# A change to a kernel

A Trainium2 kernel in raw Bass. Each change is traced through the code before it is run; then its result is given, and at the end why.

## The inputs

From the reference program:

~~~python
kernel_name = 'mk_cond_resid_d4_seqx_r4_03d825'
~~~

The reference program's inputs, by name, type and shape:

~~~text
x: float32 [64, 64, 512]
itok_B_1_198: int32 [64]
itok_B_0_7: int32 [64]
itok_B_0_6: int32 [64]
itok_B_0_3: int32 [64]
L0_cond_weights: float32 [200, 64, 64]
L1_cond_weights: float32 [8, 64, 64]
L2_cond_W: float32 [512, 512]
L2_cond_A: float32 [8, 16, 512]
L2_cond_Bm: float32 [8, 512, 16]
L2_cond_scalings: float32 [8]
L3_cond_W_base: float32 [512, 512]
L3_cond_Wt: float32 [512, 512]
L3_cond_A: float32 [4, 16, 512]
L3_cond_B_w: float32 [4, 512, 16]
L3_cond_Wp: float32 [512, 512]
L3_cond_scaling: float32 [4]
~~~

## The kernel

This version passes the check below.

~~~python
from contextlib import ExitStack
import concourse.bass as bass
from concourse import mybir
F32 = mybir.dt.float32
F32R = mybir.dt.float32r
I32 = mybir.dt.int32
ALU = mybir.AluOpType
ACT = mybir.ActivationFunctionType
ET = mybir.EngineType
NP = 32
KC = 4
NX = 4
NS = 4
NTA = 4
NV = 8
NM = 4
NY = 4
NO = 3
NU = 2
WARM = 4
QB = 4
A3T, A2T, B2T, B3T, A2N = 0, 256, 768, 1280, 1536
WA_COLS = 2048
ID, MB, AM, SC2, SC3 = 0, 128, 130, 138, 139
CC_COLS = 140
def build(nc, xT, wa, cc, w2, wbt, wt, wpt, w0t, w1, ivec, ireg, out):
    vd = nc.dram_tensor("v_table", (384, 512), F32).ap()
    with ExitStack() as ctx:
        def sb(name, shape, dt=F32):
            return ctx.enter_context(nc.sbuf_tensor(name, shape, dt))
        X = sb("X", [128, NX, 2, KC, 128])
        XS = sb("XS", [128, NS, KC, 256], F32R)
        FH = sb("FH", [128, KC, 512], F32R)
        FL = sb("FL", [128, KC, 512], F32R)
        TA2 = sb("TA2", [128, 8, 8, 16], F32R)
        TA3 = sb("TA3", [128, 8, 4, 8, 16], F32R)
        TAP = sb("TAP", [128, NTA, 8, 64], F32R)
        VP = sb("VP", [128, NV, 512], F32R)
        G3S = VP[:, :, :].rearrange("p (k h) n -> p k h n", h=2)
        W0G = sb("W0G", [128, 2 * QB, 64])
        BD0 = sb("BD0", [128, 2 * QB, 128])
        BD1 = sb("BD1", [128, 2 * QB, 128])
        W1I = sb("W1I", [128, 8, 64])
        MS = sb("MS", [128, NM, 2, 128], F32R)
        YS = sb("YS", [128, NY, 2, 512], F32R)
        W2S = YS
        OUT = sb("OUT", [128, NO, 2, 512])
        WPT = OUT[:, 0:2, :, :].rearrange("p a b n -> p (a b) n")
        B2S = sb("B2S", [128, KC, 2, 128], F32R)
        CU = sb("CU", [128, NU, 256])
        DU = sb("DU", [128, NU, 256])
        UU = sb("UU", [128, NU, 128])
        US = sb("US", [128, NU, 2, 128], F32R)
        WA = sb("WA", [128, WA_COLS])
        CC = sb("CC", [128, CC_COLS])
        W2 = sb("W2", [128, KC, 512])
        G3 = sb("G3", [128, KC, 512])
        WT = sb("WT", [128, KC, 512])
        W1R = sb("W1R", [128, 8, 64])
        PT = sb("PT", [128, KC, 64])
        IDR = sb("IDR", [128, 64], F32R)
        AMS = sb("AMS", [128, 8])
        BDM = W1R[:, :, :].rearrange("p a n -> p (a n)")
        BDS = sb("BDS", [128, 2, 512], F32R)
        A2S = sb("A2S", [128, 2, 512], F32R)
        B3S = sb("B3S", [128, KC, 2, 64], F32R)
        WPS = TA3[:, :, :, :, :].rearrange("p a e c r -> p (a e c r)").rearrange(
            "p (k h n) -> p k h n", k=KC, h=2)
        PTS = VP[:, 6, :].rearrange("p (k h n) -> p k h n", k=KC, h=2)
        BS = VP[:, 7, :]
        T3 = sb("T3", [128, 2, 512])
        V2S = sb("V2S", [128, 2, 512], F32R)
        V3S = sb("V3S", [64, 2, 512], F32R)
        IV = sb("IV", [128, 66], I32)
        IX = sb("IX", [128, 64], I32)
        IR = sb("IR", [1, 192], I32)
        bank = {n: ctx.enter_context(nc.psum_tensor(n, [128, 512], F32))
                for n in ("Y0", "Y1", "Y2", "Z0", "Z1", "U0", "U1", "M")}
        PTB, BASEB, BPB = bank["U0"], bank["U0"], bank["M"]
        V3B, V2B = bank["U1"], bank["Y2"]
        A3B = [bank[n] for n in ("M", "Z1", "U1", "Z0")]
        FB = [bank[n] for n in ("Y0", "Y1", "Z0", "Z1")]
        def sem(name):
            return ctx.enter_context(nc.semaphore(name))
        done = {e: sem(f"s_{e}") for e in ("pe", "act", "dve", "pool")}
        place = {e: {} for e in done}
        steps = {e: [] for e in done}
        s_in = {n: sem(f"s_{n}") for n in ("ix", "cc", "wa", "wt", "wpt", "w1")}
        s_w2 = [sem(f"s_w2{k}") for k in range(KC)]
        s_wbt = [sem(f"s_wbt{k}") for k in range(KC)]
        s_x = [sem(f"s_x{i}") for i in range(NX)]
        s_o = [sem(f"s_o{i}") for i in range(NO)]
        s_v = [sem(f"s_v{i}") for i in range(NV)]
        s_g = [sem(f"s_g{i}") for i in range(2)]
        s_vt = sem("s_vt")
        def step(e, name, fn):
            steps[e].append(fn)
            place[e][name] = len(steps[e])
        def after(eng, e, *name):
            eng.wait_ge(done[e], place[e][name])
        def prod(eng, o, pairs):
            for n, (l, r) in enumerate(pairs):
                last = eng.matmul(o, l, r, start=(n == 0), stop=(n == len(pairs) - 1))
            return last
        def twice(ap, n=64):
            return ap.rearrange("p (o n) -> p o n", o=1).broadcast_to([128, 2, n])
        def wa_k(at, n, k):
            return WA[:, at + n * k:at + n * (k + 1)]
        def pe_warm(eng):
            after(eng, "pool", "zero")
            z = BD0[:, 0:4, :].rearrange("p a n -> p (a n)")
            for _ in range(WARM):
                last = eng.matmul(bank["Y2"][:, 0:256], BD0[:, 0, :], z[:, 0:256], start=True, stop=True)
            return last
        def pe_f(k, l, r):
            def f(eng):
                if (l, r) == (0, 0):
                    after(eng, "act", "w2h", k)
                    after(eng, "dve" if k == 0 else "act", "g3h", k)
                elif r:
                    after(eng, "dve" if k == 0 else "pool", "g3l", k)
                else:
                    after(eng, "pool" if k == 0 else "dve", "w2l", k)
                for c in range(KC):
                    t = slice(128 * c, 128 * c + 128)
                    last = eng.matmul(FB[c][:, :], W2S[:, k, l, t], G3S[:, k, r, :],
                                      start=(k == 0 and l + r == 0), stop=(k == KC - 1 and r == 1))
                return last
            return f
        def pe_v2(eng):
            after(eng, "dve", "b2l")
            return prod(eng, V2B[:, :], [(B2S[:, k, l, :], G3S[:, k, r, :])
                                         for k in range(KC) for l, r in ((0, 0), (0, 1), (1, 0))])
        def pe_pt(eng):
            eng.wait_ge(s_in["wt"], 16)
            for c in range(KC):
                last = prod(eng, PTB[:, 128 * c:128 * c + 128],
                            [(WT[:, k, 128 * c:128 * c + 128], twice(wa_k(A3T, 64, k))) for k in range(KC)])
            return last
        def pe_v3(eng):
            after(eng, "dve", "b3l")
            for k in range(KC):
                after(eng, "dve", "wpl", k)
                for r in range(2):
                    last = eng.matmul(V3B[:, :], B3S[:, k, :, :].rearrange("p h n -> p (h n)"), WPS[:, k, r, :],
                                      start=(k + r == 0), stop=(k + r == KC))
            return last
        def pe_bp(eng):
            after(eng, "act", "pt")
            return prod(eng, BPB[:, 0:128], [(wa_k(B2T, 128, k), twice(PT[:, k, :])) for k in range(KC)])
        def pe_base(eng):
            after(eng, "act", "pt")
            after(eng, "dve", "ptl")
            for k in range(KC):
                for r in range(2):
                    last = eng.matmul(BASEB[:, :], PTS[:, k, :, :].rearrange("p h n -> p (h n)"), W2S[:, k, r, :],
                                      start=(k + r == 0), stop=(k + r == KC))
            return last
        def pe_a3(k):
            def f(eng):
                after(eng, "act", "bsh")
                after(eng, "dve", "bsl")
                after(eng, "dve", "idr")
                after(eng, "dve", "a2nl")
                after(eng, "dve", "bdl")
                if k == 1:
                    after(eng, "dve", "fl", 3)
                if k == 2:
                    after(eng, "dve", "v3d")
                if k == 3:
                    after(eng, "dve", "fl", 2)
                t = slice(128 * k, 128 * k + 128)
                repeat = IDR[:, :].rearrange("p (o n) -> p o n", o=1).broadcast_to([128, 8, 64])
                return prod(eng, A3B[k][:, :], [(BS[:, t], repeat)] +
                            [(A2S[:, l, t], BDS[:, r, :]) for l, r in ((0, 0), (0, 1), (1, 0))])
            return f
        def pe_m(i):
            def f(eng):
                after(eng, "pool", "bd", i // QB)
                if i == 0:
                    after(eng, "dve", "a3l", 0)
                else:
                    after(eng, "dve", "ml", i - 1)
                s = i % (2 * QB)
                return eng.matmul(bank["M"][:, 0:128], BD0[:, s, :], BD1[:, s, :], start=True, stop=True)
            return f
        def pe_lr1(i):
            def f(eng):
                after(eng, "dve", "xl", i)
                after(eng, "dve", "tap", i)
                if i == 0:
                    after(eng, "dve", "bsd")
                elif i == 1:
                    after(eng, "dve", "a3l", 2)
                else:
                    after(eng, "dve", "du", i - 2)
                return prod(eng, bank[f"U{i % 2}"][:, 0:256],
                            [(TAP[:, i % NTA, 2 * k:2 * k + 2, :].rearrange("p h n -> p (h n)"),
                              XS[:, i % NS, k, :]) for k in range(KC)])
            return f
        def pe_main(i):
            def f(eng):
                after(eng, "dve", "xl", i)
                if i < 3:
                    after(eng, "dve", "fl", 3)
                    after(eng, "dve", "v2l")
                else:
                    after(eng, "dve", "yl", i - 3)
                o, s = bank[f"Y{i % 3}"][:, :], i % NS
                for k in range(KC):
                    hi, lo = XS[:, s, k, 0:128], XS[:, s, k, 128:256]
                    eng.matmul(o, hi, FH[:, k, :], start=(k == 0), stop=False)
                    eng.matmul(o, hi, FL[:, k, :], start=False, stop=False)
                    last = eng.matmul(o, lo, FH[:, k, :], start=False, stop=False)
                return last
            return f
        def pe_lr2(i):
            def f(eng):
                o = bank[f"Y{i % 3}"][:, :]
                after(eng, "dve", "ul", i)
                eng.wait_ge(s_v[i % NV], 16 * (i // NV + 1))
                eng.matmul(o, US[:, i % NU, 0, :], VP[:, i % NV, :], start=False, stop=False)
                return eng.matmul(o, US[:, i % NU, 1, :], VP[:, i % NV, :], start=False, stop=True)
            return f
        def pe_left(i):
            def f(eng):
                after(eng, "dve", "yl", i)
                after(eng, "dve", "ml", i)
                if i < 2:
                    after(eng, "dve", "a3l", 3)
                if i >= 2:
                    after(eng, "act", "out", i - 2)
                m, y = MS[:, i % NM, :, :], YS[:, i % NY, :, :]
                return prod(eng, bank[f"Z{i % 2}"][:, :],
                            [(m[:, 0, :], y[:, 0, :]), (m[:, 0, :], y[:, 1, :]), (m[:, 1, :], y[:, 0, :])])
            return f
        def act_copy(out_, in_, *waits):
            def f(eng):
                for w in waits:
                    w(eng)
                return eng.activation(out_, in_, ACT.Copy)
            return f
        def w_step(e, *name):
            return lambda eng: after(eng, e, *name)
        def w_sem(s, v):
            return lambda eng: eng.wait_ge(s, v)
        def act_vh(dst, src, scale, *waits):
            def f(eng):
                for w in waits:
                    w(eng)
                return eng.activation(dst, src, ACT.Copy, scale=scale)
            return f
        def act_xh(i):
            def f(eng):
                g = i // 2
                eng.wait_ge(s_x[g % NX], 16 * (g // NX + 1))
                if i >= NS:
                    after(eng, "pe", "main", i - NS)
                    after(eng, "pe", "lr1", i - NS)
                return eng.activation(XS[:, i % NS, :, 0:128], X[:, g % NX, i % 2, :, :], ACT.Copy)
            return f
        def act_cu(i):
            def f(eng):
                after(eng, "pe", "lr1", i)
                if i >= NU:
                    after(eng, "dve", "du", i - NU)
                u = bank[f"U{i % 2}"]
                eng.activation(CU[0:64, i % NU, :], u[64:128, 0:256], ACT.Copy)
                return eng.activation(CU[64:128, i % NU, :], u[0:64, 0:256], ACT.Copy)
            return f
        def act_uh(i):
            def f(eng):
                after(eng, "dve", "uu", i)
                if i >= NU:
                    after(eng, "pe", "lr2", i - NU)
                for b in range(2):
                    c = slice(64 * b, 64 * b + 64)
                    last = eng.activation(US[:, i % NU, 0, c], UU[:, i % NU, c], ACT.Copy,
                                          scale=CC[:, MB + b:MB + b + 1])
                return last
            return f
        def act_mh(i):
            def f(eng):
                after(eng, "pe", "m", i)
                if i >= NM:
                    after(eng, "pe", "left", i - NM)
                return eng.activation(MS[:, i % NM, 0, :], bank["M"][:, 0:128], ACT.Copy)
            return f
        def act_yh(i):
            def f(eng):
                after(eng, "pe", "lr2", i)
                if i >= NY:
                    after(eng, "pe", "left", i - NY)
                return eng.activation(YS[:, i % NY, 0, :], bank[f"Y{i % 3}"][:, :], ACT.Copy)
            return f
        def act_out(i):
            def f(eng):
                g = i // 2
                after(eng, "pe", "left", i)
                if g >= NO:
                    eng.wait_ge(s_o[g % NO], 16 * (g // NO))
                return eng.activation(OUT[:, g % NO, i % 2, :], bank[f"Z{i % 2}"][:, :], ACT.Copy)
            return f
        def f32(ap):
            return ap.bitcast(F32)
        def minus(dst, src, high, *waits):
            def f(eng):
                for w in waits:
                    w(eng)
                return eng.tensor_tensor(dst, src, f32(high), ALU.subtract)
            return f
        def plus_identity(t, s, k):
            def f(eng):
                eng.wait_ge(s_in["cc"], 16)
                eng.wait_ge(s, 16)
                d = t[:, k, 128 * k:128 * k + 128]
                return eng.tensor_tensor(d, d, CC[:, ID:ID + 128], ALU.add)
            return f
        def dve_idx(eng):
            eng.wait_ge(s_in["ix"], 32)
            eng.tensor_scalar(IX[:, 0:32], IV[:, 0:32], 64.0, None, ALU.mult)
            return eng.tensor_scalar(IX[:, 32:64], IV[:, 32:64], 16.0, None, ALU.mult)
        def dve_idx2(eng):
            after(eng, "dve", "idx")
            for j in range(2):
                t = IX[:, 32 * j:32 * j + 32]
                last = eng.tensor_tensor(t, t, IV[:, 64 + j:65 + j].broadcast_to([128, 32]), ALU.add)
            return last
        def dve_w1(eng):
            eng.wait_ge(s_in["w1"], 32)
            eng.wait_ge(s_in["cc"], 16)
            for h in range(2):
                p = slice(64 * h, 64 * h + 64)
                last = eng.tensor_tensor(W1I[p, :, :], W1R[p, :, :],
                                         CC[p, 64 * h:64 * h + 64].rearrange("p (o n) -> p o n", o=1)
                                         .broadcast_to([64, 8, 64]), ALU.add)
            return last
        def dve_idr(eng):
            return eng.tensor_tensor(IDR[:, :], CC[:, ID:ID + 64], CC[:, ID + 64:ID + 128], ALU.add)
        def dve_ams(eng):
            eng.wait_ge(s_in["cc"], 16)
            return eng.tensor_scalar(AMS[:, :], CC[:, AM:AM + 8], CC[:, SC2:SC2 + 1], None, ALU.mult)
        def dve_bdm(eng):
            after(eng, "pe", "bp")
            after(eng, "dve", "ams")
            return eng.tensor_tensor(BDM[:, :].rearrange("p (a n) -> p a n", a=8),
                                     BPB[:, 0:64].rearrange("p (o n) -> p o n", o=1).broadcast_to([128, 8, 64]),
                                     AMS[:, :].rearrange("p (a o) -> p a o", o=1).broadcast_to([128, 8, 64]),
                                     ALU.mult)
        def ta3(k, h):
            return TA3[:, :, :, 2 * k + h, :].rearrange("p a e r -> p (a e) r")
        def dve_vl(dst, src, scale, high, *waits):
            def f(eng):
                for w in waits:
                    w(eng)
                return eng.scalar_tensor_tensor(out=dst, in0=src, scalar=scale, in1=f32(high),
                                                op0=ALU.mult, op1=ALU.subtract)
            return f
        def dve_xl(i):
            def f(eng):
                after(eng, "act", "xh", i)
                return eng.tensor_tensor(XS[:, i % NS, :, 128:256], X[:, (i // 2) % NX, i % 2, :, :],
                                         f32(XS[:, i % NS, :, 0:128]), ALU.subtract)
            return f
        def dve_tap(i, sel):
            def f(eng):
                if i >= NTA:
                    after(eng, "pe", "lr1", i - NTA)
                if i == 0:
                    after(eng, "dve", "a3l", 3)
                    after(eng, "dve", "a2l")
                for b in range(2):
                    a, e = sel[2 * i + b]
                    c = 32 * b
                    eng.tensor_copy(TAP[:, i % NTA, :, c:c + 16],
                                    TA2[:, bass.DynSlice(a, 1), :, :].rearrange("p o k r -> p (o k) r"))
                    last = eng.tensor_copy(TAP[:, i % NTA, :, c + 16:c + 32],
                                           TA3[:, bass.DynSlice(a, 1), bass.DynSlice(e, 1), :, :]
                                           .rearrange("p o q k r -> p (o q k) r"))
                return last
            return f
        def dve_du(i):
            def f(eng):
                after(eng, "act", "cu", i)
                if i >= NU:
                    after(eng, "dve", "uu", i - NU)
                return eng.tensor_tensor(DU[:, i % NU, :], bank[f"U{i % 2}"][:, 0:256], CU[:, i % NU, :], ALU.add)
            return f
        def dve_uu(i):
            def f(eng):
                after(eng, "dve", "du", i)
                if i >= NU:
                    after(eng, "act", "uh", i - NU)
                    after(eng, "dve", "ul", i - NU)
                d = DU[:, i % NU, :]
                return eng.tensor_tensor(UU[:, i % NU, :], d[:, 0:128], d[:, 128:256], ALU.add)
            return f
        def dve_ul(i):
            def f(eng):
                after(eng, "act", "uh", i)
                for b in range(2):
                    c = slice(64 * b, 64 * b + 64)
                    last = eng.scalar_tensor_tensor(out=US[:, i % NU, 1, c], in0=UU[:, i % NU, c],
                                                    scalar=CC[:, MB + b:MB + b + 1],
                                                    in1=f32(US[:, i % NU, 0, c]), op0=ALU.mult, op1=ALU.subtract)
                return last
            return f
        def dve_ml(i):
            return minus(MS[:, i % NM, 1, :], bank["M"][:, 0:128], MS[:, i % NM, 0, :],
                         w_step("act", "mh", i))
        def dve_yl(i):
            return minus(YS[:, i % NY, 1, :], bank[f"Y{i % 3}"][:, :], YS[:, i % NY, 0, :],
                         w_step("act", "yh", i))
        def pool_zero(eng):
            return eng.memset(BD0[:, :, :], 0.0)
        def pool_zero1(eng):
            return eng.memset(BD1[:, :, :], 0.0)
        def pool_g3l(k):
            if k == 0:
                return minus(W2S[:, 0, 1, :], W2[:, 0, :], W2S[:, 0, 0, :], w_step("act", "w2h", 0))
            return minus(G3S[:, k, 1, :], G3[:, k, :], G3S[:, k, 0, :], w_step("act", "g3h", k))
        def pool_w0(q, least=0, most=QB):
            def f(eng):
                if q == 0:
                    after(eng, "dve", "idx2")
                if q >= 2:
                    after(eng, "pool", "bd", q - 2)
                for j in range(least, most):
                    i = QB * q + j
                    eng.indirect_dma_start(out=W0G[:, i % (2 * QB), :], out_offset=None, in_=w0t,
                                           in_offset=bass.IndirectOffsetOnAxis(ap=IX[:, i:i + 1], axis=0)
                                           ).then_inc(s_g[q % 2], 16)
            return f
        def pool_v(i):
            def f(eng):
                after(eng, "pool", "bd", i // QB)
                if i == 0:
                    eng.wait_ge(s_vt, 64)
                if i >= NV:
                    after(eng, "pe", "lr2", i - NV)
                elif i >= NV - 2:
                    after(eng, "pe", "a3", KC - 1)
                eng.indirect_dma_start(out=f32(VP[:, i % NV, :]), out_offset=None, in_=vd,
                                       in_offset=bass.IndirectOffsetOnAxis(ap=IX[:, 32 + i:33 + i], axis=0)
                                       ).then_inc(s_v[i % NV], 16)
            return f
        def pool_bd(q, sel):
            def f(eng):
                if q == 0:
                    after(eng, "pe", "warm")
                    after(eng, "pool", "g3l", KC - 1)
                    after(eng, "dve", "w1i")
                    eng.wait_ge(s_in["cc"], 16)
                if q >= 2:
                    after(eng, "pe", "m", QB * (q - 1) - 1)
                for g in range(q, min(q + 2, NP // QB)):
                    eng.wait_ge(s_g[g % 2], 16 * QB * (g // 2 + 1))
                for i in range(max(QB * (q - 1), 0), QB * q):
                    eng.wait_ge(s_v[i % NV], 16 * (i // NV + 1))
                for j in range(QB):
                    i = QB * q + j
                    for b in range(2):
                        p, c = slice(64 * b, 64 * b + 64), slice(64 * b, 64 * b + 64)
                        eng.tensor_copy(BD1[p, i % (2 * QB), c],
                                        W1I[p, bass.DynSlice(sel[2 * i + b], 1), :].rearrange("p o n -> p (o n)"))
                r = slice(QB * (q % 2), QB * (q % 2) + QB)
                for b in range(2):
                    p, c = slice(64 * b, 64 * b + 64), slice(64 * b, 64 * b + 64)
                    last = eng.tensor_tensor(BD0[p, r, c], W0G[p, r, :],
                                             CC[p, 64 * b:64 * b + 64].rearrange("p (o n) -> p o n", o=1)
                                             .broadcast_to([64, QB, 64]), ALU.add)
                return last
            return f
        step("pe", ("warm",), pe_warm)
        for k in range(KC):
            for l, r in ((0, 0), (0, 1), (1, 0)) if k == 0 else ((0, 0), (1, 0), (0, 1)):
                step("pe", ("f", k, l, r), pe_f(k, l, r))
        step("pe", ("v2",), pe_v2)
        step("pe", ("pt",), pe_pt)
        step("pe", ("v3",), pe_v3)
        step("pe", ("base",), pe_base)
        step("pe", ("bp",), pe_bp)
        step("pe", ("main", 0), pe_main(0))
        for k in range(KC):
            step("pe", ("a3", k), pe_a3(k))
        fns = {"main": pe_main, "m": pe_m, "lr1": pe_lr1, "lr2": pe_lr2, "left": pe_left}
        order = [("m", 0), ("main", 1), ("lr1", 0), ("lr1", 1), ("main", 2),
                 ("lr2", 0), ("lr2", 1), ("lr1", 2), ("m", 1), ("lr1", 3), ("left", 0)]
        for i in range(3, NP - 1):
            order += [("main", i), ("lr2", i - 1), ("lr1", i + 1), ("m", i - 1), ("left", i - 2)]
        i = NP - 1
        order += [("main", i), ("lr2", i - 1), ("m", i - 1), ("left", i - 2), ("lr2", i), ("m", i),
                  ("left", i - 1), ("left", i)]
        for name, i in order:
            step("pe", (name, i), fns[name](i))
        sc2, sc3 = CC[:, SC2:SC2 + 1], CC[0:64, SC3:SC3 + 1]
        a2v = WA[:, A2T:A2T + 512].rearrange("p (k a r) -> p k a r", k=KC, a=8)
        def act_a2h(eng):
            eng.wait_ge(s_in["wa"], 16)
            for k in range(KC):
                last = eng.activation(TA2[:, :, 2 * k, :], a2v[:, k, :, :], ACT.Copy)
            return last
        def dve_a2l(eng):
            after(eng, "act", "a2h")
            for k in range(KC):
                last = eng.tensor_tensor(TA2[:, :, 2 * k + 1, :], a2v[:, k, :, :], f32(TA2[:, :, 2 * k, :]),
                                         ALU.subtract)
            return last
        b2v = WA[:, B2T:B2T + 512].rearrange("p (k n) -> p k n", k=KC)
        b3v = WA[:, B3T:B3T + 256].rearrange("p (k n) -> p k n", k=KC)
        a2n = WA[:, A2N:A2N + 512]
        last_f = ("pe", "f", KC - 1, 0, 1)
        step("act", ("w2h", 0), act_copy(W2S[:, 0, 0, :], W2[:, 0, :], w_step("dve", "g2", 0)))
        for k in range(1, KC):
            step("act", ("w2h", k), act_copy(W2S[:, k, 0, :], W2[:, k, :], w_step("dve", "g2", k)))
            step("act", ("g3h", k), act_copy(G3S[:, k, 0, :], G3[:, k, :], w_step("dve", "g3", k)))
        step("act", ("b2h",), act_copy(B2S[:, :, 0, :], b2v, w_sem(s_in["wa"], 16)))
        step("act", ("b3h",), act_copy(B3S[:, :, 0, :], b3v, w_sem(s_in["wa"], 16)))
        step("act", ("a2h",), act_a2h)
        step("act", ("a2nh",), act_copy(A2S[:, 0, :], a2n))
        step("act", ("xh", 0), act_xh(0))
        for c in range(KC):
            step("act", ("fh", c), act_copy(FH[:, c, :], FB[c][:, :], w_step(*last_f)))
        for k in range(KC):
            step("act", ("wph", k), act_copy(WPS[:, k, 0, :], WPT[:, k, :], w_sem(s_in["wpt"], 16)))
        step("act", ("v2h",), act_vh(V2S[:, 0, :], V2B[:, :], sc2, w_step("pe", "v2"), w_sem(s_in["cc"], 16)))
        step("act", ("pt",), act_copy(PT[:, :, :], PTB[:, :].rearrange("p (k n) -> p k n", k=KC)[:, :, 0:64],
                                      w_step("pe", "pt")))
        step("act", ("pth",), act_copy(PTS[:, :, 0, :], PTB[:, :].rearrange("p (k n) -> p k n", k=KC)[:, :, 0:64]))
        step("act", ("xh", 1), act_xh(1))
        step("act", ("v3c",), act_copy(T3[0:64, 0, :], V3B[64:128, :], w_step("pe", "v3")))
        step("act", ("bsc",), act_copy(T3[64:128, 0, :], BASEB[0:64, :], w_step("pe", "base")))
        step("act", ("bsh",), act_copy(BS[64:128, :], T3[64:128, 1, :], w_step("dve", "bsd")))
        step("act", ("bdh",), act_copy(BDS[:, 0, :], BDM[:, :], w_step("dve", "bdm")))
        step("act", ("v3h",), act_vh(V3S[:, 0, :], T3[0:64, 1, :], sc3, w_step("dve", "v3d")))
        step("act", ("xh", 2), act_xh(2))
        for k in range(KC):
            step("act", ("a3h", k), act_copy(ta3(k, 0), A3B[k][:, :].rearrange("p (c r) -> p c r", r=16),
                                             w_step("pe", "a3", k)))
        fns = {"cu": act_cu, "mh": act_mh, "uh": act_uh, "xh": act_xh, "yh": act_yh, "out": act_out}
        order = [("mh", 0), ("cu", 0), ("cu", 1), ("uh", 0), ("uh", 1), ("xh", 3), ("yh", 0), ("yh", 1),
                 ("cu", 2), ("mh", 1), ("uh", 2), ("xh", 4), ("xh", 5)]
        for i in range(3, NP + 3):
            order += [("cu", i)] * (i < NP) + [("mh", i - 2)] * (3 < i < NP) + [("out", i - 3)]
            order += [("uh", i)] * (i < NP) + [("xh", i + 3)] * (i + 3 < NP)
            order += [("mh", i - 1)] * (i == NP - 1) + [("yh", i - 1)] * (i <= NP) + [("mh", i - 1)] * (i == NP)
        for name, i in order:
            step("act", (name, i), fns[name](i))
        def g3h0(eng):
            after(eng, "dve", "g3", 0)
            return eng.tensor_copy(G3S[:, 0, 0, :], G3[:, 0, :])
        def bsd(eng):
            after(eng, "act", "bsc")
            return eng.tensor_tensor(T3[64:128, 1, :], BASEB[64:128, :], T3[64:128, 0, :], ALU.add)
        def v3d(eng):
            after(eng, "act", "v3c")
            return eng.tensor_tensor(T3[0:64, 1, :], V3B[0:64, :], T3[0:64, 0, :], ALU.add)
        for k in range(KC):
            step("dve", ("g2", k), plus_identity(W2, s_w2[k], k))
            step("dve", ("g3", k), plus_identity(G3, s_wbt[k], k))
            if k == 0:
                step("dve", ("g3h", 0), g3h0)
                step("dve", ("g3l", 0), minus(G3S[:, 0, 1, :], G3[:, 0, :], G3S[:, 0, 0, :], w_step("dve", "g3h", 0)))
            else:
                step("dve", ("w2l", k), minus(W2S[:, k, 1, :], W2[:, k, :], W2S[:, k, 0, :], w_step("act", "w2h", k)))
            if k == 1:
                step("dve", ("idx",), dve_idx)
                step("dve", ("idx2",), dve_idx2)
        step("dve", ("b2l",), minus(B2S[:, :, 1, :], b2v, B2S[:, :, 0, :], w_step("act", "b2h")))
        step("dve", ("b3l",), minus(B3S[:, :, 1, :], b3v, B3S[:, :, 0, :], w_step("act", "b3h")))
        step("dve", ("ams",), dve_ams)
        step("dve", ("w1i",), dve_w1)
        step("dve", ("idr",), dve_idr)
        step("dve", ("xl", 0), dve_xl(0))
        for c in range(KC):
            step("dve", ("fl", c), minus(FL[:, c, :], FB[c][:, :], FH[:, c, :], w_step("act", "fh", c)))
        for k in range(KC):
            step("dve", ("wpl", k), minus(WPS[:, k, 1, :], WPT[:, k, :], WPS[:, k, 0, :], w_step("act", "wph", k)))
        step("dve", ("v2l",), dve_vl(V2S[:, 1, :], V2B[:, :], sc2, V2S[:, 0, :], w_step("act", "v2h")))
        step("dve", ("a2nl",), minus(A2S[:, 1, :], a2n, A2S[:, 0, :], w_step("act", "a2nh")))
        step("dve", ("ptl",), minus(PTS[:, :, 1, :], PT[:, :, :], PTS[:, :, 0, :], w_step("act", "pth")))
        step("dve", ("xl", 1), dve_xl(1))
        step("dve", ("v3d",), v3d)
        step("dve", ("bsd",), bsd)
        step("dve", ("bdm",), dve_bdm)
        step("dve", ("bsl",), minus(BS[0:64, :], T3[64:128, 1, :], BS[64:128, :], w_step("act", "bsh")))
        step("dve", ("bdl",), minus(BDS[:, 1, :], BDM[:, :], BDS[:, 0, :], w_step("act", "bdh")))
        step("dve", ("v3l",), dve_vl(V3S[:, 1, :], T3[0:64, 1, :], sc3, V3S[:, 0, :], w_step("act", "v3h")))
        step("dve", ("a2l",), dve_a2l)
        step("dve", ("xl", 2), dve_xl(2))
        for k in range(KC):
            step("dve", ("a3l", k), minus(ta3(k, 1), A3B[k][:, :].rearrange("p (c r) -> p c r", r=16),
                                          ta3(k, 0), w_step("act", "a3h", k)))
        selp, seld = {}, {}
        def loads(eng_t, off, count, most):
            return nc.values_load_multi_w_load_instructions(
                IR[0:1, off:off + count], engines=[eng_t], min_val=0, max_val=most,
                skip_runtime_bounds_check_because="rows of the adapter tables, by the reference")[1]
        def load_ae(g):
            def f(eng):
                a = loads(ET.DVE, 64 + 16 * g, 16, 7)
                e = loads(ET.DVE, 128 + 16 * g, 16, 3)
                for b in range(16):
                    seld[16 * g + b] = (a[b], e[b])
            return f
        pre = {("dve", ("ams",)): load_ae(0)}
        fns = {"du": dve_du, "uu": dve_uu, "ul": dve_ul, "ml": dve_ml, "xl": dve_xl, "yl": dve_yl,
               "tap": lambda i: dve_tap(i, seld)}
        order = [("tap", 0), ("tap", 1), ("ml", 0), ("du", 0), ("uu", 0), ("du", 1), ("uu", 1), ("ul", 0),
                 ("ul", 1), ("tap", 2), ("tap", 3), ("xl", 3), ("yl", 0), ("yl", 1),
                 ("du", 2), ("uu", 2), ("ml", 1), ("ul", 2), ("tap", 4), ("xl", 4), ("xl", 5)]
        for i in range(3, NP + 1):
            order += [("du", i), ("uu", i)] * (i < NP) + [("ml", i - 2)] * (3 < i < NP)
            order += [("ul", i)] * (i < NP) + [("tap", i + 2)] * (i + 2 < NP) + [("xl", i + 3)] * (i + 3 < NP)
            order += [("ml", i - 1)] * (i == NP - 1) + [("yl", i - 1)] + [("ml", i - 1)] * (i == NP)
        for name, i in order:
            if name == "tap" and i and i % 8 == 0:
                pre[("dve", (name, i))] = load_ae(i // 8)
            step("dve", (name, i), fns[name](i))
        def load_w1(g):
            def f(eng):
                for b, v in enumerate(loads(ET.Pool, 32 * g, 32, 7)):
                    selp[32 * g + b] = v
            return f
        pool = [(("zero",), pool_zero), (("zero1",), pool_zero1), (("w2l", 0), pool_g3l(0)), (None, pool_w0(0, 0, 1)),
                (("g3l", 1), pool_g3l(1)), (None, pool_w0(0, 1, 2)), (("g3l", 2), pool_g3l(2)),
                (None, pool_w0(0, 2, 3)), (("g3l", 3), pool_g3l(3)), (None, pool_w0(0, 3, 4)),
                (None, pool_w0(1)), (("bd", 0), pool_bd(0, selp))]
        NQ = NP // QB
        for q in range(NQ):
            pool += [(None, pool_v(QB * q + j)) for j in range(QB)]
            if q + 2 < NQ:
                pool.append((None, pool_w0(q + 2)))
            if q + 1 < NQ:
                pool.append((("bd", q + 1), pool_bd(q + 1, selp)))
        n = 0
        for name, _ in pool:
            if name is not None:
                n += 1
                place["pool"][name] = n
        def run(e, eng):
            names = {v: k for k, v in place[e].items()}
            for n, fn in enumerate(steps[e]):
                first = pre.get((e, names[n + 1]))
                if first:
                    first(eng)
                fn(eng).then_inc(done[e], 1)
        block = ctx.enter_context(nc.Block())
        @block.sync
        def _(eng):
            for k in range(KC):
                eng.dma_start(W2[:, k, :], w2[:, k, :]).then_inc(s_w2[k], 16)
                eng.dma_start(G3[:, k, :], wbt[:, k, :]).then_inc(s_wbt[k], 16)
                if k == 0:
                    eng.dma_start(CC[:, :], cc).then_inc(s_in["cc"], 16)
                if k == 1:
                    eng.dma_start(IV[:, :], ivec).then_inc(s_in["ix"], 16)
                    eng.dma_start(IR[:, :], ireg).then_inc(s_in["ix"], 16)
            eng.dma_start(WA[:, :], wa).then_inc(s_in["wa"], 16)
            for h in range(2):
                eng.dma_start(W1R[64 * h:64 * h + 64, :, :], w1).then_inc(s_in["w1"], 16)
            eng.dma_start(WT[:, :, :], wt).then_inc(s_in["wt"], 16)
            def load_x(g):
                if g >= NX:
                    after(eng, "dve", "xl", 2 * (g - NX) + 1)
                eng.dma_start(X[:, g % NX, :, :, :], xT[g]).then_inc(s_x[g % NX], 16)
            def store(g):
                if g == NP // 2 - 1:
                    for j in range(2):
                        i = 2 * g + j
                        after(eng, "act", "out", i)
                        eng.dma_start(out[128 * i:128 * i + 128, :], OUT[:, g % NO, j, :]).then_inc(s_o[g % NO], 16)
                    return
                after(eng, "act", "out", 2 * g + 1)
                eng.dma_start(out[256 * g:256 * g + 256, :].rearrange("(j p) n -> p j n", p=128),
                              OUT[:, g % NO, :, :]).then_inc(s_o[g % NO], 16)
            load_x(0)
            eng.dma_start(WPT[:, :, :], wpt).then_inc(s_in["wpt"], 16)
            load_x(1)
            after(eng, "dve", "v2l")
            for h in range(2):
                eng.dma_start(vd[192 * h:192 * h + 128, :], f32(V2S[:, h, :])).then_inc(s_vt, 16)
            after(eng, "dve", "v3l")
            for h in range(2):
                eng.dma_start(vd[192 * h + 128:192 * h + 192, :], f32(V3S[:, h, :])).then_inc(s_vt, 16)
            for g in range(2, NX):
                load_x(g)
            for g in range(NP // 2):
                if g + NX < NP // 2:
                    load_x(g + NX)
                store(g)
            for s in range(NO):
                eng.wait_ge(s_o[s], 16 * (len(range(s, NP // 2, NO)) + (s == (NP // 2 - 1) % NO)))
        @block.tensor
        def _(eng):
            run("pe", eng)
        @block.scalar
        def _(eng):
            run("act", eng)
        @block.vector
        def _(eng):
            run("dve", eng)
        @block.gpsimd
        def _(eng):
            for name, fn in pool:
                if name is not None and name[0] == "bd" and name[1] % 4 == 0:
                    eng.wait_ge(s_in["ix"], 32)
                    load_w1(name[1] // 4)(eng)
                last = fn(eng)
                if name is not None:
                    last.then_inc(done["pool"], 1)
def kernel(x, itok_B_1_198, itok_B_0_7, itok_B_0_6, itok_B_0_3, L0_cond_weights, L1_cond_weights,
           L2_cond_W, L2_cond_A, L2_cond_Bm, L2_cond_scalings, L3_cond_W_base, L3_cond_Wt, L3_cond_A,
           L3_cond_B_w, L3_cond_Wp, L3_cond_scaling):
    import numpy as np
    import concourse.bacc as bacc
    from concourse.bass_utils import run_bass_kernel_spmd
    f = lambda a: np.asarray(a)
    x = f(x)
    i0, i1, ia, ie = (f(a) for a in (itok_B_1_198, itok_B_0_7, itok_B_0_6, itok_B_0_3))
    def chunks(m):
        n = m.shape[1]
        return m.reshape(4, 128, n).transpose(1, 0, 2).reshape(128, 4 * n)
    a2, b2, a3, b3 = f(L2_cond_A), f(L2_cond_Bm), f(L3_cond_A), f(L3_cond_B_w)
    wa = np.concatenate([
        chunks(a3.transpose(2, 0, 1).reshape(512, 64)),
        chunks(a2.transpose(2, 0, 1).reshape(512, 128)),
        chunks(b2.transpose(1, 0, 2).reshape(512, 128)),
        chunks(b3.transpose(1, 0, 2).reshape(512, 64)),
        a2.reshape(128, 512)], axis=1)
    p = np.arange(128)
    masks = ((p // 32) % 2)[:, None] == np.arange(2)[None, :]
    am = (p // 16)[:, None] == np.arange(8)[None, :]
    sc2 = np.repeat(f(L2_cond_scalings), 16)[:, None]
    sc3 = np.concatenate([np.repeat(f(L3_cond_scaling), 16)] * 2)[:, None]
    cc = np.concatenate([np.eye(128, dtype=np.float32), masks.astype(np.float32), am.astype(np.float32),
                         sc2, sc3], axis=1)
    xT = x.reshape(4096, 512).T.reshape(4, 128, 16, 2, 128).transpose(2, 1, 3, 0, 4)
    layer = (p // 16) % 2
    icon = np.stack([p % 64, (p // 64) * 192 + layer * 128 + p % 16], axis=1).astype(np.int32)
    ivec = np.concatenate([
        np.repeat(i0.reshape(32, 2).T, 64, axis=0),
        np.stack([np.repeat(np.stack([ia.reshape(32, 2).T, ie.reshape(32, 2).T], axis=1), 16, axis=1)] * 2)
        .reshape(128, 32),
        icon], axis=1)
    ireg = np.concatenate([i1, ia, ie])[None, :]
    arrays = {
        "xT": xT, "wa": wa, "cc": cc,
        "w2": chunks(f(L2_cond_W)), "wbt": chunks(f(L3_cond_W_base).T),
        "wt": chunks(f(L3_cond_Wt)), "wpt": chunks(f(L3_cond_Wp).T),
        "w0t": f(L0_cond_weights).transpose(0, 2, 1).reshape(12800, 64),
        "w1": f(L1_cond_weights).transpose(1, 0, 2),
        "ivec": ivec, "ireg": ireg,
    }
    arrays = {n: np.ascontiguousarray(a) for n, a in arrays.items()}
    nc = bacc.Bacc("TRN2", target_bir_lowering=False, num_devices=1)
    ap = {n: nc.dram_tensor(n, a.shape, mybir.dt.from_np(a.dtype), kind="ExternalInput").ap()
          for n, a in arrays.items()}
    out = nc.dram_tensor("out", (64, 64, 512), F32, kind="ExternalOutput").ap()
    for n in ("w2", "wbt", "wt", "wpt"):
        ap[n] = ap[n].rearrange("p (k n) -> p k n", k=4)
    build(nc, **ap, out=out.rearrange("b c t -> (b c) t"))
    r = run_bass_kernel_spmd(nc, [arrays], core_ids=[0])
    return r.results[0]["out"]
~~~

## The check

Each version is built for the chip and then run in the instruction-level simulator with its race detector on. The run must end, and the outputs must be finite and agree with the reference within bounds. A version can fail by a data race, a semaphore race, a deadlock, NaN or inf, wrong values, a read of memory that it has not written, or a refusal by the build. The simulator fills memory that was never written with NaN and refuses most reads of bytes that still belong to an earlier tile. The race detector takes semaphore waits and drains, with what follows from them, as order. Queue order serves between TensorE's matmuls and transposes, except in the row-tile case below; on another engine it does not order a compute instruction's write after an earlier compute instruction's read, whatever the distance. It also counts as data races, when nothing orders them, two engines on one PSUM bank and 32-partition quadrant, reads included; two matmuls from different row tiles of one tiling mode into one bank and quadrant; and two Pool instructions in which different Q7 cores both read or both write the same 16 partitions, the cores being counted from each operand's start partition. A wait on an engine's compute instruction covers its earlier compute instructions. Most reads of SBUF or PSUM bytes last written under another tensor's name are refused, padding included.

## Change 1, to the kernel above

~~~diff
--- before.py
+++ after.py
@@ -524,9 +524,9 @@
         for k in range(KC):
             step("act", ("wph", k), act_copy(WPS[:, k, 0, :], WPT[:, k, :], w_sem(s_in["wpt"], 16)))
         step("act", ("v2h",), act_vh(V2S[:, 0, :], V2B[:, :], sc2, w_step("pe", "v2"), w_sem(s_in["cc"], 16)))
-        step("act", ("pt",), act_copy(PT[:, :, :], PTB[:, :].rearrange("p (k n) -> p k n", k=KC)[:, :, 0:64],
-                                      w_step("pe", "pt")))
-        step("act", ("pth",), act_copy(PTS[:, :, 0, :], PTB[:, :].rearrange("p (k n) -> p k n", k=KC)[:, :, 0:64]))
+        step("act", ("pth",), act_copy(PTS[:, :, 0, :], PTB[:, :].rearrange("p (k n) -> p k n", k=KC)[:, :, 0:64],
+                                       w_step("pe", "pt")))
+        step("act", ("pt",), act_copy(PT[:, :, :], PTB[:, :].rearrange("p (k n) -> p k n", k=KC)[:, :, 0:64]))
         step("act", ("xh", 1), act_xh(1))
         step("act", ("v3c",), act_copy(T3[0:64, 0, :], V3B[64:128, :], w_step("pe", "v3")))
         step("act", ("bsc",), act_copy(T3[64:128, 0, :], BASEB[0:64, :], w_step("pe", "base")))
@@ -578,7 +578,7 @@
             step("dve", ("wpl", k), minus(WPS[:, k, 1, :], WPT[:, k, :], WPS[:, k, 0, :], w_step("act", "wph", k)))
         step("dve", ("v2l",), dve_vl(V2S[:, 1, :], V2B[:, :], sc2, V2S[:, 0, :], w_step("act", "v2h")))
         step("dve", ("a2nl",), minus(A2S[:, 1, :], a2n, A2S[:, 0, :], w_step("act", "a2nh")))
-        step("dve", ("ptl",), minus(PTS[:, :, 1, :], PT[:, :, :], PTS[:, :, 0, :], w_step("act", "pth")))
+        step("dve", ("ptl",), minus(PTS[:, :, 1, :], PTB[:, :].rearrange("p (k n) -> p k n", k=KC)[:, :, 0:64], PTS[:, :, 0, :], w_step("act", "pth")))
         step("dve", ("xl", 1), dve_xl(1))
         step("dve", ("v3d",), v3d)
         step("dve", ("bsd",), bsd)
~~~

### Trace

1. Hunk 1 swaps two ScalarE steps. `("pth",)` now comes first and carries `w_step("pe", "pt")`. `("pt",)` follows with no wait. Both read `PTB`, which is bank U0; one writes `PTS[:, :, 0, :]` (VP slot 6), the other `PT`. Hunk 2 changes the middle operand of the VectorE step `("ptl",)` from `PT[:, :, :]` to the view of `PTB` with columns 0:64 of each 128, and keeps `w_step("act", "pth")`.

2. Step counts. The numbers come from `place[e][name] = len(steps[e])`, looked up when each engine's block is run. Let `pth` take value p; `pt` is then p+1. Before the change `pt` was p and `pth` p+1. No step was added or removed, so every other ScalarE, VectorE and TensorE value stays. The totals are consistent.

3. Does the new first step have its data? `pth` waits for TensorE's `pt` step, whose last matmul is for c = 3, columns 384:512 of U0. A wait on an engine's compute instruction covers its earlier compute instructions, so c = 0..2 are covered too. `pt` without a wait follows `pth` on the same sequencer, so the same wait stands ahead of it. The RAW edge into both reads is closed.

4. Operands of the new `ptl`. The destination is `PTS[:, :, 1, :]`, shape [128, 4, 64], F32R in SBUF. Input 0 is PSUM fp32 [128, 4, 64], and input 1 is `f32(PTS[:, :, 0, :])` in SBUF, the same shape. Only one tensor input comes from PSUM, which the Trainium skill's page "PSUM — Partial Sum Buffer" permits. The start is partition 0 and fp32 aligned. Values: PT was an unscaled fp32 copy of that same view, so the subtraction gives the same residual. Nothing here is refused or numerically off.

5. Is U0 rewritten while `ptl` still reads it? The next writer of the bank is `pe_base`, which has `after(eng, "act", "pt")` and `after(eng, "dve", "ptl")`. The first wait now asks for p+1 and covers `pth` as well; the second covers the new VectorE read. The later `lr1` writes to U0 follow `base`, and the first of them waits on `bsd`. The WAR edge is closed by these two waits.

6. Who uses `PT`? `pe_bp` reads it after `after(eng, "act", "pt")`, value p+1, so its writer is ordered. `pe_base` reads both halves of `PTS`; `pth` is below p+1 and `ptl` is waited for by name. VP slot 6 is refilled only by `pool_v(6)`, behind `a3` of KC - 1. No stale reader appears.

7. Can ScalarE and VectorE now be in U0 together? ScalarE runs `pth` (reads U0, increments to p), then `pt` (reads U0, increments to p+1), all 128 partitions. VectorE's `ptl` leaves its wait at p and reads U0 across all 128 partitions. At value p the ScalarE `pt` instruction has not completed; it is just behind `pth` in the queue and waits for nothing.

8. Could some other edge separate the two reads? For `pt` before `ptl`: the nearest VectorE steps ahead of `ptl` are `a2nl` (waits for `a2nh`), `v2l` (waits for `v2h`), `wpl` and `fl`, and each ScalarE step that these and the VectorE steps before them wait for precedes `pth`. None implies p+1. For `ptl` before `pt`: `pt` carries no wait at all, and `pth`'s only wait is on TensorE's `pt`. Earlier ScalarE waits on VectorE are for `g2` and `g3`, far before `ptl`. No path exists in either direction.

9. Before the change this pair did not exist: `ptl` read `PT` in SBUF, after both ScalarE reads of U0. The check counts two engines on one bank and quadrant, reads included. The skill's PSUM page agrees: ScalarE-read with VectorE-read of one bank × quadrant raised `PSUM_COLLISION` in every execute measured. All four quadrants of U0 are shared.

10. Comparison with the neighbours: `v2h`/`v2l` on Y2, `fh`/`fl` per bank, `v3c`/`v3d` on U1 and `bsc`/`bsd` on U0 each have VectorE wait for the sole or last ScalarE reader of that bank at that stage. Only `pth`/`ptl` now has a second ScalarE read trailing.

11. Weighing: no wait can hang, since `ptl` needs only p and `pt` needs nothing new; no unwritten bytes are read, and values would agree. The one fault is the unordered pair `pt` (ScalarE) and `ptl` (VectorE) on bank U0, absent an edge on every schedule. A reported PSUM bank conflict is the forecast.

Verdict before the run: it fails with a data race (chance of passing: 4 in 100).

### Result

The version failed with a data race.

~~~text
PsumBankConflict: PSUM bank conflict (core 0): DVE READ(U0) and the earlier Activation READ(U0) both use PSUM bank 5, partitions 0-31, and nothing orders them: the earlier instruction is Activation instruction #26 and engine DVE is only synchronized with Activation instructions through #25.
Prior Instruction I-1447 : ACT Activation out=[dt.float32@PT_set:[[256, 128], [1, 256]]] in=[dt.float32@U0_set:[[512, 128], [128, 4], [1, 64]], 0, 1, 0] func=ActivationFunctionType.Copy  update:S[s_act]++1
Current Instruction I-2252 : DVE TensorTensor wait:S[s_act]>=22 out=[dt.float32r@VP_set+3136:[[4096, 128], [128, 4], [1, 64]]] in=[dt.float32@U0_set:[[512, 128], [128, 4], [1, 64]], dt.float32@VP_set+3072:[[4096, 128], [128, 4], [1, 64]]] op=AluOpType.subtract  update:S[s_dve]++1
~~~

## Trying a fix

Steps 7 and 8 found this. Activation #26 is `pt`, value 23 of s_act, still reading U0 (PSUM bank 5); `ptl` waits only for 22, which is `pth`, #25. A repair must make `ptl` wait for `pt`, the last ScalarE reader.

~~~diff
--- before.py
+++ after.py
@@ -579,5 +579,5 @@
         step("dve", ("v2l",), dve_vl(V2S[:, 1, :], V2B[:, :], sc2, V2S[:, 0, :], w_step("act", "v2h")))
         step("dve", ("a2nl",), minus(A2S[:, 1, :], a2n, A2S[:, 0, :], w_step("act", "a2nh")))
-        step("dve", ("ptl",), minus(PTS[:, :, 1, :], PTB[:, :].rearrange("p (k n) -> p k n", k=KC)[:, :, 0:64], PTS[:, :, 0, :], w_step("act", "pth")))
+        step("dve", ("ptl",), minus(PTS[:, :, 1, :], PTB[:, :].rearrange("p (k n) -> p k n", k=KC)[:, :, 0:64], PTS[:, :, 0, :], w_step("act", "pt")))
         step("dve", ("xl", 1), dve_xl(1))
         step("dve", ("v3d",), v3d)
~~~

With the wait at 23, both ScalarE reads of U0 finish before `ptl` reads it, and the write of `PTS` by `pth` is covered as well. `pe_base` still waits for `pt` and `ptl` before it rewrites the bank. No step is added, so no count moves, and `pt` waits for nothing on VectorE, so no cycle arises. A second fault hidden by the first is the small remaining risk. Chance of passing: 96 in 100.

The patched version passed the check.

The pass confirms that one wait orders the two U0 reads and that the check finds no second fault behind the first; it was not run on a chip. The patch cures the fault and keeps the swap and the `PTB` operand. It gives up the overlap of `pt` with `ptl`. "A repair must make `ptl` wait for `pt`" is too strong: `pt` waiting for `ptl` would also order them. No other place needs mending.

## Why change 1 failed

The rule is in the check's text and the Trainium skill's page "PSUM — Partial Sum Buffer": two engines may not use one bank and quadrant together, reads included. Before the change `ptl` read `PT` from SBUF, and its wait on `pth`, then the later step, covered both ScalarE reads of U0. A chip would be harmed if the reads overlap, with `PSUM_COLLISION` and mostly wrong data; overlap of this pair is likely but not run.

The trace in hindsight. The forecast was right. Steps 7 and 8 decided it and hold: `ptl` leaves its wait with `pt` still outstanding, and no edge runs either way. The failing run bears out step 8's argument that no other path orders the pair. The message names partitions 0-31; the operands printed in it cover 128 partitions, as step 9 says. Step 6 is inexact in one point that changes nothing: `pool_v(6)` is only the first refill of VP slot 6. `pool_v(14)`, `pool_v(22)` and `pool_v(30)` refill it as well, each behind `lr2` of `i - NV`.

To carry over. When two steps that read one PSUM bank on one engine are swapped, or a reader on another engine is moved from an SBUF copy to that bank, check that each of those reads that shares a quadrant with it is ordered against it, before or after, by a wait or by what follows from other waits. A wait for the step that wrote its other input need not cover a read queued behind that step.
